# A change to a kernel

A Trainium2 kernel in raw Bass. Each change is traced through the code before it is run; then its result is given, and at the end why.

## The inputs

From the reference program:

~~~python
kernel_name = 'mk_gps_d2_gnn_r16_2d9c27'
~~~

The reference program's inputs, by name, type and shape:

~~~text
x: float32 [625, 1024]
src: int32 [20625]
dst: int32 [20625]
edge_type_8: int32 [20625]
L0_gnn_weight: float32 [8, 1024, 1024]
L0_gnn_root: float32 [1024, 1024]
L0_gnn_bias: float32 [1024]
L0_gnn_w_gate: float32 [2048, 1024]
L0_gnn_b_gate: float32 [1024]
L0_mix_W_qkv: float32 [3072, 1024]
L0_mix_b_qkv: float32 [3072]
L0_mix_W_proj: float32 [1024, 1024]
L0_mix_b_proj: float32 [1024]
L0_mix_proj_mat: float32 [64, 64]
L0_ffn_ln_g: float32 [1024]
L0_ffn_ln_b: float32 [1024]
L0_ffn_w1: float32 [256, 1024]
L0_ffn_w2: float32 [1024, 256]
L1_gnn_W: float32 [1024, 1024]
L1_gnn_b: float32 [1024]
L1_mix_Wq: float32 [1024, 1024]
L1_mix_bq: float32 [1024]
L1_mix_Wk: float32 [1024, 1024]
L1_mix_bk: float32 [1024]
L1_mix_Wv: float32 [1024, 1024]
L1_mix_bv: float32 [1024]
L1_mix_Wo: float32 [1024, 1024]
L1_mix_bo: float32 [1024]
L1_mix_P: float32 [64, 64]
L1_ffn_Wg_s: float32 [128, 1024]
L1_ffn_Wu_s: float32 [128, 1024]
L1_ffn_Wd_s: float32 [1024, 128]
L1_ffn_Wg: float32 [8, 128, 1024]
L1_ffn_Wu: float32 [8, 128, 1024]
L1_ffn_Wd: float32 [8, 1024, 128]
L1_ffn_Wr: float32 [8, 1024]
L1_ffn_rb: float32 [8]
~~~

## The kernel

This version passes the check below. Parts that the changes do not touch are left out, as marked.

~~~python
import itertools
import numpy as np
import concourse.bass as bass
from concourse import mybir
from concourse.alu_op_type import AluOpType as ALU
F32 = mybir.dt.float32
F32R = mybir.dt.float32r
F16 = mybir.dt.float16
BF16 = mybir.dt.bfloat16
I32 = mybir.dt.int32
I16 = mybir.dt.int16
U16 = mybir.dt.uint16
ACT = mybir.ActivationFunctionType
AX = mybir.AxisListType
NODES, D = 625, 1024
# ... lines 16 to 24 left out
NEXP = 8
# ... lines 26 to 41 left out
def build(nc, a, out):
    PE, DVE, ALE, POOL, SP = nc.tensor, nc.vector, nc.scalar, nc.gpsimd, nc.sync
    sems = {}
    def S(name):
        if name not in sems:
            sems[name] = nc.alloc_semaphore(name)
        return sems[name]
# ... lines 49 to 58 left out
    R_A = region(50176)
# ... lines 60 to 121 left out
    pre_t0 = nc.dram_tensor("pre_t0", [4, 4, 128, NODES], F32, kind="Internal").ap()
    pre_t = nc.dram_tensor("pre_t", [4, 4, 128, NODES], F32, kind="Internal").ap()
    cw_dram = nc.dram_tensor("cw_dram", [1, NEXP * NODES], F32, kind="Internal").ap()
# ... lines 125 to 202 left out
    def split_chunk(c, q, turn):
        POOL.wait_ge(S(f"landed{q % NST}"), 16 * turn)
        POOL.wait_ge(S("w_used"), c + 1)
        POOL.tensor_tensor(w_hi[:, q, :], w_stage[:, q % NST, :], zero[:].to_broadcast([128, 512]),
# ... lines 207 to 223 left out
    PIECES = [(0, slice(0, NODES)), (1, slice(0, NODES)), (2, slice(0, NODES)), (3, slice(0, 314)), (3, slice(314, NODES))]
# ... lines 225 to 262 left out
    for n in (xt_hi, xt_lo):
        DVE.tensor_copy(n[:, :, NODES:NP2], zero[:].unsqueeze(1).to_broadcast([128, KT, 1]))
    done = {"chunks": 0, "groups": 0}
    DVE.sem_inc(S("bank_free"), T)
# ... lines 267 to 359 left out
    def dense_to_pre(groups, bias0, side):
# ... lines 361 to 363 left out
        def load_bias(g):
            ALE.wait_ge(S("bank_free"), (g + g0) * T + T)
            r = bias0 + L0_ORDER[g]
            ALE.dma_start(bias_p[:], a["bias"][r:r + 1, :].to_broadcast([P, 512])).then_inc(S("b" + tag), 16)
# ... lines 368 to 376 left out
                DVE.tensor_tensor(ring[:, m, :], ps[0:P, m, :], bias_p[:], ALU.add).then_inc(S("bank_free"), 1)
        def evacuate_half(g, b, h):
# ... lines 379 to 387 left out
            hn = min(hn, NODES - h0)
# ... lines 389 to 560 left out
    def bucket_counts(evacuate):
# ... lines 562 to 581 left out
        for b in (0, half):
            DVE.tensor_tensor(key_hot[:, b:b + half], e_key[:].unsqueeze(1).to_broadcast([P, half, EC]),
                              iota16[0:P, b:b + half].unsqueeze(2).to_broadcast([P, half, EC]), ALU.is_equal)
# ... lines 585 to 626 left out
    def positions(evacuate):
        DVE.tensor_tensor(scan[:], scan[:], b_off[:].unsqueeze(2).to_broadcast([P, NBUCKET, EC]), ALU.add)
# ... lines 629 to 722 left out
    def beside(dense, evacuate, evacuate_half, load_bias):
# ... lines 724 to 744 left out
        mk_zero = sig(ALE.activation(adj[:].bitcast(F32), zero[0:P, :].to_broadcast([P, NBUCKET * NB // 2]), ACT.Copy), "act_step")
# ... lines 746 to 856 left out
    qt = at("a0_qt", [128, 2, NODES], F32, R_RING + 5120)
# ... lines 858 to 892 left out
    def sp_late(c):
# ... lines 894 to 905 left out
        if c == C_PROJ + 4:
            SP.dma_start(bias_p[:], a["bias"][B_PROJ0:B_PROJ0 + 2, :].rearrange("(o g) f -> o g f", o=1).to_broadcast(
                [P, 2, 512])).then_inc(S("ld_bp"), 16)
        if c == C_GATE + 4:
            SP.wait_ge(S("wq_done"), 2)
            SP.dma_start(lng[:], a["ln_g"].to_broadcast([P, D])).then_inc(S("ld_ln"), 16)
            SP.dma_start(lnb[:], a["ln_b"].to_broadcast([P, D])).then_inc(S("ld_ln"), 16)
# ... lines 913 to 943 left out
    def feed_act(k, n):
        ALE.wait_ge(S("feed_full"), n + 1)
        ALE.activation(xt_hi[:, k, 0:C1], ps[:, 5 + n % 2, 0:C1], ACT.Copy)
        ALE.activation(xt_hi[:, k, C1:NODES], ps[:, 7, 128 * (n % 2):128 * (n % 2) + P], ACT.Copy).then_inc(S("feed_hi"), 1)
    def feed_dve(k, n):
        DVE.wait_ge(S("feed_hi"), n + 1)
        DVE.tensor_tensor(xt_lo[:, k, 0:C1], ps[:, 5 + n % 2, 0:C1], xt_hi[:, k, 0:C1].bitcast(F32), ALU.subtract)
        DVE.tensor_tensor(xt_lo[:, k, C1:NODES], ps[:, 7, 128 * (n % 2):128 * (n % 2) + P],
                          xt_hi[:, k, C1:NODES].bitcast(F32), ALU.subtract).then_inc(S("feed_lo"), 1)
# ... lines 953 to 1046 left out
        ALE.activation(fview, fview, ACT.Exp, scale=att_scale, bias=eps_t[:]).then_inc(S("a0_E"), 1)
# ... lines 1048 to 1071 left out
    def counts_dve(r):
# ... lines 1073 to 1077 left out
        DVE.reciprocal(rcnt[:, 0:NODES], rcnt[:, 0:NODES]).then_inc(S("rcnt"), 1)
    def att_dve_front(r):
# ... lines 1080 to 1084 left out
        for i in range(2):
            DVE.tensor_tensor(qkf[:, i, 0:4, :].rearrange("p t (s f) -> p (t s) f", s=2),
                              ps[0:P, 5 + i, :].rearrange("p (t f) -> p t f", f=64),
                              mx[:, i, 0:8].unsqueeze(2).to_broadcast([P, 8, 64]), ALU.subtract)
        DVE.tensor_tensor(qkf[:, :, 4, :].rearrange("p i (s f) -> p i s f", s=2),
                          ps[0:P, 7, 0:256].rearrange("p (i s f) -> p i s f", i=2, f=64),
                          mx[:, :, 8:10].unsqueeze(3).to_broadcast([P, 2, 2, 64]), ALU.subtract).then_inc(S("a0_Bd"), 1)
        DVE.wait_ge(S("a0_C"), r + 1)
        DVE.tensor_copy(qft[:, C1:NODES], ps[:, 6, 0:P])
# ... lines 1094 to 1098 left out
    def att_dve_back(r, heads):
# ... lines 1100 to 1107 left out
        for bk, m0, n in parts:
            v_ = ps[0:P, bk, 0:130 * n].rearrange("p (t f) -> p t f", f=130)
            t_ = DVE.tensor_tensor(heads[:, m0:m0 + n, :].rearrange("p t (s f) -> p t s f", s=2),
                                   v_[:, :, 0:128].rearrange("p t (s f) -> p t s f", s=2),
                                   den[:, m0:m0 + n, :].unsqueeze(3).to_broadcast([P, n, 2, 64]), ALU.mult)
# ... lines 1113 to 1155 left out
                DVE.tensor_tensor(u_, u_, ps[0:P, m, :], ALU.add).then_inc(S("bank_free"), 1)
# ... lines 1157 to 1193 left out
        ALE.activation(wf, wf, ACT.Copy, scale=rgam[:, i:i + 1], bias=MAGIC).then_inc(S("w_round"), 1)
# ... lines 1195 to 1222 left out
        DVE.tensor_tensor(o, o, ps[0:P, m, :], ALU.add).then_inc(S("bank_free"), 1)
# ... lines 1224 to 1257 left out
        DVE.tensor_tensor(z[:, m, c], nat[:, m, c], ps[0:P, m, :], ALU.mult).then_inc(S("bank_free"), 1)
# ... lines 1259 to 1332 left out
    def find_rank(h, width, rank, beside=None):
# ... lines 1334 to 1395 left out
        for r in range(4):
# ... lines 1397 to 1400 left out
            DVE.tensor_tensor(q_hot8[:], q_top8[:].unsqueeze(1).to_broadcast([P, 15, 8]),
                              q_thr[:].unsqueeze(2).to_broadcast([P, 15, 8]), ALU.is_ge)
# ... lines 1403 to 1532 left out
    hqt = at("hqt", [128, KT, NODES], BF16, R_XN)
    gl = at("gl", [P, T, FFN0], F32, R_NAT)
    glq = at("glq", [P, T, FFN0], BF16, R_EXTRA)
    glt = at("glt", [128, FFN0 // 128, NODES], BF16, R_XN)
# ... lines 1537 to 1651 left out
    c_nat = at("c_nat", [P, T, NODES], F32, R_NAT)
# ... lines 1653 to 1693 left out
    def load_qk(h):
# ... lines 1695 to 1701 left out
        for i in range(2):
            SP.dma_start(qt_of(h)[:, i, 0:NODES], pre_t[2 * i + h // HALF, h % HALF]).then_inc(S(f"a1_qk{h % 2}"), 16)
# ... lines 1704 to 1729 left out
    def load_bias1(g):
        ALE.wait_ge(S("bank_free"), (g + g0) * T + T)
        r = B_PRE1 + L1_ORDER[g]
        ALE.dma_start(bias_l1[:], a["bias"][r:r + 1, :].to_broadcast([P, 512])).then_inc(S("ld_bl1"), 16)
# ... lines 1734 to 1761 left out
    ALE.dma_start(bias_o[:], a["bias"][B_PROJ1:B_PROJ1 + 2, :].rearrange("(o g) f -> o g f", o=1).to_broadcast(
# ... lines 1763 to 1899 left out
            DVE.tensor_tensor(o, ps[0:P, m, :], bias_l1[:], ALU.add).then_inc(S("bank_free"), 1)
    def evac_turned(g, b):
# ... lines 1902 to 1908 left out
        for m in pieces_of(b):
            DVE.wait_ge(S(f"stl1_{m}"), 16 * g + 16)
            for h, (h0, hn) in enumerate(EVEN):
                if b < 3 or m == 3 + h:
                    hn = min(hn, NODES - h0)
# ... lines 1914 to 1921 left out
    def att1_dve(s):
# ... lines 1923 to 1939 left out
        if s in D_STEP:
# ... lines 1941 to 1949 left out
            for bk, m0, n in parts:
                v_ = ps[0:P, bk, 0:130 * n].rearrange("p (t f) -> p t f", f=130)
                t_ = DVE.tensor_tensor(ao1[:, m0:m0 + n, h * 128:(h + 1) * 128].rearrange("p t (s f) -> p t s f", s=2),
                                       v_[:, :, 0:128].rearrange("p t (s f) -> p t s f", s=2),
                                       den[:, m0:m0 + n, :].unsqueeze(3).to_broadcast([P, n, 2, 64]), ALU.mult)
# ... lines 1955 to 1962 left out
        DVE.scalar_tensor_tensor(o, ps[0:P, m, :], dis[:, m:m + 1], o, ALU.mult, ALU.add).then_inc(S("bank_free"), 1)
    DVE.tensor_copy(c_nat[:], relation_counts(REL - 1).rearrange("p (t x) -> p t x", x=NB)[:, :, 0:NODES])
# ... lines 1965 to 1969 left out
    def ct_dve(k):
        DVE.wait_ge(S("ct_full"), k + 1)
        parts = ((ps[0:P, 5, 0:C1], slice(0, C1)), (ps[0:P, 6, 0:C2], slice(C1, NODES)))
# ... lines 1973 to 1978 left out
    def add_bias_o(g):
        DVE.wait_ge(S("ld_bo"), 16)
        o = x1[:, :, g * 512:(g + 1) * 512]
        DVE.tensor_tensor(o, o, bias_o[:, g, :].unsqueeze(1).to_broadcast([P, T, 512]), ALU.add)
# ... lines 1983 to 2017 left out
        DVE.tensor_tensor(o, o, ps[0:P, m, :], ALU.add).then_inc(S("bank_free"), 1)
# ... lines 2019 to 2038 left out
    mk = dma(rb[:], a["rb"].to_broadcast([P, NEXP]), "ld_wr")
# ... lines 2040 to 2082 left out
    cw_b = at("cw_b", [128, NEXP, NODES], F32, R_A)
    ht_routed = at("ht_routed", [128, NEXP, NODES], F32R, R_A)
    ht_shared = at("ht_shared", [128, NODES], F32R, R_EXTRA + 8192)
# ... lines 2086 to 2125 left out
        t_.then_inc(S("hid_turn"), 1)
    def beside_experts(g):
        def between(s, m):
            if g == 1 and m == T - 1 and s in (1, 3, 5):
                if s == 1:
                    turn_cw()
                else:
                    turn_hid(s // 2 - 1)
        return between
    for g in range(1, G_UP):
        dense_turned(g, c0, g0, g > 1, beside_experts(g))
    for c in range(4):
        PE.wait_ge(S("split_done"), NST + c0 + G_UP * KT + c + 1)
        for kk in range(2):
            k = 2 * c + kk
            for b in range(2):
                if k == 0:
                    PE.wait_ge(S("bank_free"), (G_UP + g0) * T + (3 if b == 0 else 5))
                f = slice(kk * 256 + b * 128, kk * 256 + b * 128 + 128)
                for h, (h0, hn) in enumerate(EVEN):
                    last = three(ps[:, 2 * b + h, 0:hn], w_hi[:, c, f], w_lo[:, c, f], xt_hi[:, k, h0:h0 + hn],
                                 xt_lo[:, k, h0:h0 + hn], k == 0, k == KT - 1)
                    if kk == 1 and (b, h) == (1, 1):
                        last.then_inc(S("w_used"), 1)
                    elif k == KT - 1 and (b, h) != (1, 0):
                        last.then_inc(S("bank_full"), 2)
    DVE.wait_ge(S("router"), 3)
    DVE.tensor_tensor(pr[:], ps[0:P, 5, 0:T * NEXP].rearrange("p (t e) -> p t e", t=T),
                      rb[:].unsqueeze(1).to_broadcast([P, T, NEXP]), ALU.add)
    mk = sig(DVE.drain(), "dve_step")
    wait(ALE, mk)
    mk = sig(ALE.activation(pr[:], pr[:], ACT.Sigmoid), "act_step")
    wait(DVE, mk)
    pj = pr[:].unsqueeze(2).to_broadcast([P, T, NEXP, NEXP])
    pe_ = pr[:].unsqueeze(3).to_broadcast([P, T, NEXP, NEXP])
    DVE.tensor_tensor(gt[:], pj, pe_, ALU.is_gt)
    DVE.tensor_tensor(eq[:], pj, pe_, ALU.is_equal)
    DVE.drain()
    DVE.tensor_tensor(eq[:], eq[:], below[:].unsqueeze(1).to_broadcast([P, T, NEXP, NEXP]), ALU.mult)
    DVE.drain()
    DVE.tensor_tensor(gt[:], gt[:], eq[:], ALU.add)
    DVE.drain()
    DVE.tensor_reduce(cw[:], gt[:], AX.X, ALU.add)
    DVE.drain()
    DVE.tensor_scalar(cw[:], cw[:], 2.0, None, ALU.is_lt)
    DVE.drain()
    DVE.tensor_tensor(cw[:], cw[:], pr[:], ALU.mult)
    DVE.drain()
    mk_cw = sig(DVE.drain(), "cw_nat")
    for m in range(T):
        s_ = sil[m % 4]
        blocks = ps[0:P, m, 0:4 * HID].rearrange("p (e w h) -> p e w h", w=2, h=HID)
        wait_bank(ALE, 0, m, c0, g0)
        if m >= 4:
            ALE.wait_ge(S("bank_free"), (g0 + 1) * T + m - 3)
        ALE.activation(s_[:], blocks[:, :, 0, :], ACT.Silu).then_inc(S("sil_done"), 1)
        DVE.wait_ge(S("sil_done"), m + 1)
        DVE.tensor_tensor(hid[:, m, :].rearrange("p (e h) -> p e h", e=2), s_[:], blocks[:, :, 1, :],
                          ALU.mult).then_inc(S("bank_free"), 1)
    def silu_turned(e):
        g, j = e // 2, e % 2
        ALE.wait_ge(S("w_used"), NSL + c0 + g * KT + (4 * j + 2 if e < NEXP else 4))
        ALE.wait_ge(S("bank_free"), (g + g0 + 1) * T + 2 * j)
        for h, (h0, hn) in enumerate(EVEN):
            hn = min(hn, NODES - h0)
            t_ = ALE.activation(sil_t[:, h0:h0 + hn], ps[:, h, 0:hn], ACT.Silu)
        t_.then_inc(S("bank_free"), 1)
    def times_up(e):
        g, j = e // 2, e % 2
        DVE.wait_ge(S("w_used"), NSL + c0 + g * KT + (4 * j + 4 if e < NEXP else 4))
        DVE.wait_ge(S("bank_free"), (g + g0 + 1) * T + 2 * j + 1)
        for h, (h0, hn) in enumerate(EVEN):
            hn = min(hn, NODES - h0)
            t_ = DVE.tensor_tensor(hid_t[:, e, h0:h0 + hn], sil_t[:, h0:h0 + hn], ps[:, 2 + h, 0:hn], ALU.mult)
            if h == 1 or j == 1 or e == NEXP:
                t_.then_inc(S("bank_free"), 1)
        if e == NEXP:
            DVE.wait_ge(S("bank_free"), (g + g0 + 1) * T + 3)
            DVE.sem_inc(S("bank_free"), 2)
    def weigh(e):
# ... lines 2206 to 2211 stand in the diff
        ALE.activation(ht_hi(e), hid_t[:, e, 0:NODES], ACT.Copy).then_inc(S("ht_high"), 1)
        DVE.wait_ge(S("ht_high"), e + 1)
        DVE.tensor_tensor(ht_lo[:, e, 0:NODES], hid_t[:, e, 0:NODES], ht_hi(e).bitcast(F32), ALU.subtract).then_inc(S("ht_low"), 1)
    silu_turned(2)
    DVE.wait_ge(S("cw_turn"), 1)
    DVE.tensor_copy(lgt[:, 0:C1], ps[0:NEXP, 4, 0:C1])
# ... lines 2218 to 2239 stand in the diff
    c0, g0 = done["chunks"], done["groups"]
    y = out.rearrange("(t p) d -> t p d", p=P)
    def down_part(h, experts, rows):
        for m in rows:
            for e in experts:
                c = c0 + h * (NEXP + 1) + e
                q = c % NSL
                if m == 0:
                    PE.wait_ge(S("split_done"), NST + c + 1)
                    PE.wait_ge(S("ht_low"), e + 1)
                if e == 0:
                    PE.wait_ge(S("bank_free"), (h + g0) * T + (m + 1 if h else (1, 1, 2, 3, 3)[m]))
                t_ = three(ps[0:P, m, :], ht_hi(e)[:, m * P:(m + 1) * P], ht_lo[:, e, m * P:(m + 1) * P],
                           w_hi[:, q, :], w_lo[:, q, :], e == 0, e == NEXP)
                if m == T - 1:
                    t_.then_inc(S("w_used"), 1)
                elif e == NEXP:
                    t_.then_inc(S("bank_full"), 1)
    for e in range(NEXP + 1):
        down_part(0, (e,), range(T))
    down_part(1, (0,), range(T))
    down_part(1, range(1, NEXP + 1), range(T))
    n_part = [0]
    for h in range(2):
        for m in range(T):
            if m < T - 1:
                DVE.wait_ge(S("bank_full"), (h + g0) * (T - 1) + m + 1)
            else:
                DVE.wait_ge(S("w_used"), NSL + c0 + (h + 1) * (NEXP + 1))
            cols = ((0, 512),) if (h, m) != (1, T - 1) else ((0, 256), (256, 512))
            for f, (b, e) in enumerate(cols):
                n_part[0] += 1
                o = x1[:, m, h * 512 + b:h * 512 + e]
                DVE.tensor_tensor(o, o, ps[0:P, m, b:e], ALU.add).then_inc(S("y_done"), 1)
                eng = (ALE, SP)[n_part[0] % 2]
                eng.wait_ge(S("y_done"), n_part[0])
                eng.dma_start(y[m, :, h * 512 + b:h * 512 + e], o).then_inc(S("st_out"), 16)
            if h == 0:
                DVE.wait_ge(S("y_done"), n_part[0])
                DVE.sem_inc(S("bank_free"), 1)
    for eng in (ALE, SP):
        eng.wait_ge(S("st_out"), 16 * n_part[0])
def kernel(**inputs):
    from concourse import bacc
    from concourse.bass_utils import run_bass_kernel_spmd
    v = {k: np.asarray(x) for k, x in inputs.items()}
    def chunks(wt):
        n = wt.shape[1] // 512
        return wt.reshape(KT, 128, n, 512).transpose(2, 0, 1, 3).reshape(n * KT, 128, 512)
    gate = v["L0_gnn_w_gate"]
    ups = np.stack([v["L1_ffn_Wg"], v["L1_ffn_Wu"]], axis=1).reshape(NEXP * 2 * HID, D).T
    shared = np.concatenate([v["L1_ffn_Wg_s"], v["L1_ffn_Wu_s"]], axis=0).T
    shared = shared.reshape(4, 2, 128, 2 * HID).transpose(0, 2, 1, 3).reshape(4, 128, 512)
    downs = np.concatenate([v["L1_ffn_Wd"], v["L1_ffn_Wd_s"][None]], axis=0)
    downs = downs.transpose(0, 2, 1).reshape(NEXP + 1, 128, 2, 512).transpose(2, 0, 1, 3).reshape(-1, 128, 512)
    stream = np.concatenate(
        [chunks(v["L0_gnn_root"]), chunks(gate[D:]), chunks(v["L0_mix_W_qkv"].T), chunks(v["L0_mix_W_proj"].T)]
        + [chunks(v["L0_gnn_weight"][r]) for r in range(REL)]
        + [chunks(gate[:D])]
        + [chunks(v[n].T) for n in ("L1_gnn_W", "L1_mix_Wq", "L1_mix_Wk", "L1_mix_Wv", "L1_mix_Wo")]
        + [chunks(ups), shared, downs])
    bias = np.concatenate([v[n] for n in ("L0_gnn_bias", "L0_gnn_b_gate", "L0_mix_b_qkv", "L0_mix_b_proj", "L1_gnn_b",
                                          "L1_mix_bq", "L1_mix_bk", "L1_mix_bv", "L1_mix_bo")]).reshape(NBIAS, 512)
    arrays = {
        "stream": stream, "bias": bias, "x": v["x"], "src": v["src"], "dst": v["dst"], "typ": v["edge_type_8"],
        "pm0": v["L0_mix_proj_mat"].T, "pm1": v["L1_mix_P"].T, "ln_g": v["L0_ffn_ln_g"][None], "ln_b": v["L0_ffn_ln_b"][None],
        "w1t": v["L0_ffn_w1"].T.reshape(KT, 128, FFN0).transpose(1, 0, 2),
        "w2t": v["L0_ffn_w2"].T.reshape(FFN0 // 128, 128, D).transpose(1, 0, 2),
        "wrt": v["L1_ffn_Wr"].T.reshape(KT, 128, NEXP).transpose(1, 0, 2), "rb": v["L1_ffn_rb"][None],
    }
    nc = bacc.Bacc("TRN2", target_bir_lowering=False, num_devices=1)
    feed, aps = {}, {}
    for k, x in arrays.items():
        feed["in_" + k] = np.ascontiguousarray(x)
        aps[k] = nc.dram_tensor("in_" + k, x.shape, mybir.dt.from_np(x.dtype), kind="ExternalInput").ap()
    out = nc.dram_tensor("out_x", [NODES, D], F32, kind="ExternalOutput").ap()
    build(nc, aps, out)
    r = run_bass_kernel_spmd(nc, [feed], core_ids=[0])
    return r.results[0]["out_x"]
~~~

## The check

Each version is built for the chip and then run in the instruction-level simulator with its race detector on. The run must end, and the outputs must be finite and agree with the reference within bounds. A version can fail by a data race, a semaphore race, a deadlock, NaN or inf, wrong values, a read of memory that it has not written, or a refusal by the build. The simulator fills memory that was never written with NaN and refuses most reads of bytes that still belong to an earlier tile. The race detector takes semaphore waits and drains, with what follows from them, as order. Queue order serves between TensorE's matmuls and transposes, except in the row-tile case below; on another engine it does not order a compute instruction's write after an earlier compute instruction's read, whatever the distance. It also counts as data races, when nothing orders them, two engines on one PSUM bank and 32-partition quadrant, reads included; two matmuls from different row tiles of one tiling mode into one bank and quadrant; and two Pool instructions in which different Q7 cores both read or both write the same 16 partitions, the cores being counted from each operand's start partition. A wait on an engine's compute instruction covers its earlier compute instructions. Most reads of SBUF or PSUM bytes last written under another tensor's name are refused, padding included.

## Change 1, to the kernel above

~~~diff
--- before.py
+++ after.py
@@ -2206,6 +2206,7 @@
         if e < 2:
             DVE.wait_ge(S("hid_copied"), e + 1)
         if e < NEXP:
+            DVE.wait_ge(S(f"cw_pair{e // 2}"), 16)
             DVE.tensor_tensor(hid_t[:, e, 0:NODES], hid_t[:, e, 0:NODES], cw_b[:, e, :], ALU.mult)
         DVE.drain().then_inc(S("ht_full"), 1)
         ALE.wait_ge(S("ht_full"), e + 1)
@@ -2218,22 +2219,25 @@
     DVE.tensor_copy(lgt[:, C1:NODES], ps[0:NEXP, 6, 384:384 + P]).then_inc(S("cw_copied"), 1)
     ALE.wait_ge(S("cw_copied"), 1)
     ALE.dma_start(cw_dram.rearrange("a (e n) -> (a e) n", e=NEXP), lgt[:, 0:NODES]).then_inc(S("cw_moved"), 16)
+    ALE.wait_ge(S("cw_moved"), 16)
+    for i in range(4):
+        ALE.dma_start(cw_b[:, 2 * i:2 * i + 2, :].rearrange("p e n -> p (e n)"),
+                      cw_dram[:, 2 * i * NODES:(2 * i + 2) * NODES].to_broadcast([128, 2 * NODES])).then_inc(S(f"cw_pair{i}"), 16)
     for e in range(2):
         ALE.wait_ge(S("hid_turn"), e + 1)
-        if e == 0:
-            ALE.wait_ge(S("cw_moved"), 16)
-            ALE.dma_start(cw_b[:].rearrange("p e n -> p (e n)"), cw_dram.to_broadcast([128, NEXP * NODES])).then_inc(S("cw_moved"), 16)
         ALE.activation(hid_t[:, e, 0:C1], ps[:, 5 + 2 * e, 0:C1], ACT.Copy)
         ALE.activation(hid_t[:, e, C1:NODES], ps[:, 6, 256 * e:256 * e + P], ACT.Copy).then_inc(S("hid_copied"), 1)
     times_up(2)
     silu_turned(3)
     times_up(3)
-    DVE.wait_ge(S("cw_moved"), 32)
-    for e in range(4, NEXP + 1):
+    for e, ready in ((4, (0, 1)), (5, (2, 3)), (6, (4,)), (7, (5, 6))):
         silu_turned(e)
-        for r in {4: (0, 1), 5: (2, 3), 6: (4,), 7: (5,), 8: (6, 7)}[e]:
+        for r in ready:
             weigh(r)
         times_up(e)
+    weigh(NEXP - 1)
+    silu_turned(NEXP)
+    times_up(NEXP)
     weigh(NEXP)
     done["chunks"] += G_UP * KT + 4
     done["groups"] += G_UP + 1
~~~

### Trace

Step 1. The hunks in order.
- Hunk 1, in `weigh`: for e < NEXP a DVE wait on `cw_pair{e // 2}` at 16 is put before the multiply of `hid_t[:, e]` by `cw_b[:, e]`.
- Hunk 2a: after the `cw_dram` store, ALE waits `cw_moved` 16 and issues four DMAs into `cw_b[:, 2i:2i+2, :]`, one semaphore `cw_pair0..3` each.
- Hunk 2b: the single `cw_b` DMA inside the `hid_turn` loop goes, and with it the second `cw_moved` increment and DVE's wait for 32.
- Hunk 2c: the expert loop runs e = 4..7 with weighs (0,1), (2,3), (4), (5,6). Then come `weigh(7)`, `silu_turned(8)`, `times_up(8)`, `weigh(8)`. Touched: `hid_t`, `sil_t`, `ht_hi`, `ht_lo`, banks 0-3, `bank_free`.

Step 2. Shapes of the pair DMAs. For i = 0 the source is `cw_dram[:, 0:1250]`, for i = 3 it is `cw_dram[:, 7500:8750]` if 2*i*NODES is misread. Computed properly, 2*3*625 = 3750, so i = 3 takes 3750:5000, which ends exactly at NEXP*NODES = 5000; the 7500 figure is withdrawn. The destination is two planes of 625, flattened to 1250 contiguous elements per partition, matching the broadcast [128, 1250]. The four pieces cover all eight planes without overlap, at 5000 bytes apiece.

Step 3. Is the `cw_dram` read ordered after its write? The store carries `.then_inc(S("cw_moved"), 16)`, and `ALE.wait_ge(S("cw_moved"), 16)` stands in front of the first pair DMA. The Trainium skill's DMA page says that only the full 16 means the data landed, and that is the value waited for. One DMA per pair semaphore also avoids the shared-semaphore hazard on that page.

Step 4. The pair DMAs no longer follow `hid_turn` 1. Could an old reader of R_A be exposed? They still follow `cw_copied`, which follows DVE's `cw_turn` wait, so earlier DVE work and PE work up to `turn_cw` is covered. What the removed wait added was PE work between s = 1 and s = 3: expert matmuls on `xt_hi`, `xt_lo` and weight slots, plus `turn_hid(0)`. `turn_hid(1)` still ran after the old DMA could start, so `hid` was not protected by it. The placement of other R_A tenants is in left-out lines; nothing printed shows an exposed reader.

Step 5. `ht_routed` shares R_A with `cw_b`, both [128, NEXP, NODES] of 4-byte elements. Can `ht_hi(e)` destroy a weight not yet read, or collide with a DMA? For e = 0, DVE waits `cw_pair0`, multiplies, drains with `ht_full`, and ALE waits `ht_full` 1 before writing `ht_hi(0)`. Assuming `ht_hi(e)` is plane e (its body is not printed), it covers just the plane consumed; plane 1 stays `cw_b` until `weigh(1)`. The same holds at e = 7 with `cw_pair3`. Order and names agree.

Step 6. Semaphore progress with `silu_turned(8)` moved later. For g = 3, with base B = (g0+4)*T, `silu_turned(6)` raises `bank_free` to B+1, `times_up(6)` to B+2, `silu_turned(7)` to B+3, `times_up(7)` to B+5. The shared matmuls wait for B+3 and B+5; `silu_turned(8)` waits for B+5, then reaches B+6, and `times_up(8)` goes to B+8 and adds 2, giving B+10. `weigh(7)` needs only `times_up(7)` and `cw_pair3`, so ALE's `ht_full` 8 wait before `silu_turned(8)` can be met. No cycle arises, and `sil_t` reuse stays ordered by these waits. `ht_full`, `ht_high` and `ht_low` still count in order 0..8.

Step 7. Each `weigh(e)` now sits at a new distance from the `times_up(e)` that wrote `hid_t[:, e]`, both on DVE. Is there a drain between? The only drain is the one inside `weigh`, after its multiply.
- e = 2, 3: written before the loop; `weigh(0)` and `weigh(1)` drain before `weigh(2)`.
- e = 4: `times_up(4)`, then `weigh(2)` and `weigh(3)` drain, then `weigh(4)`.
- e = 5: `times_up(5)`, `weigh(4)` drains, then `weigh(5)`.
- e = 6: `times_up(6)`, `weigh(5)` drains, then `weigh(6)`.
- e = 7: the loop's last trip is `silu_turned(7)`, `weigh(5)`, `weigh(6)`, `times_up(7)`. The next DVE work is `weigh(7)`.

Step 8. The e = 7 case in full. `times_up(7)` ends with two instructions, `DVE.tensor_tensor(hid_t[:, e, h0:h0 + hn], sil_t[...], ps[0:..., 2 + h ...])` in effect for h = 0 and 1, each incrementing `bank_free`. Its `if e == NEXP` wait is not taken. In `weigh(7)` the `hid_copied` wait is skipped, `cw_pair3` is waited for, and `DVE.tensor_tensor(hid_t[:, e, 0:NODES], hid_t[:, e, 0:NODES], cw_b[:, e, :], ALU.mult)` reads all 625 columns at once. Does `cw_pair3` order it? Its DMA was issued before `silu_turned(3)` and waits on nothing from `times_up(7)`. No DVE wait consumes the `bank_free` values B+4 or B+5 there. The h = 1 write is thus directly followed by a dependent read. The skill's VectorE page says that the per-op DRAIN does not make a same-engine read-after-write safe. The old order had `weigh(6)`, with its drain, between `times_up(7)` and `weigh(7)`.

Step 9. `weigh(8)` directly follows `times_up(8)`, but has no multiply: its first DVE act is the drain, and ALE waits on that. `PE` takes `ht_low` as before. Nothing further.

Step 10. Weighing. The DMA split and the semaphore counts hold on the printed lines; the earlier R_A write is the only other uncertainty. The read of `hid_t[:, 7]` right behind its unfinished writes is unordered on every schedule, so the race detector is expected to stop at `weigh(7)`: a data race.

Verdict before the run: it fails with a data race (chance of passing: 4 in 100).

### Result

The version failed with a data race.

~~~text
RaceCondition: Single-core race (core 0)
READ(hid_t_17852) without proper synchronization with prior op WRITE(hid_t_17852) which is DVE instruction #2614, but this READ is only synchronized with DVE instructions through #2612.
Prior Instruction I-18984 : DVE TensorTensor wait:S[bank_free]>=233 out=[dt.float32@hid_t_17852_set+4382:[[5634, 128], [1, 314]]] in=[dt.float32@sil_t_17857_set:[[626, 128], [1, 314]], dt.float32@ps_set+1024:[[4096, 128], [1, 314]]] op=AluOpType.mult  update:S[bank_free]++1
Current Instruction I-18987 : DVE TensorTensor wait:S[cw_pair3]>=16 out=[dt.float32@hid_t_17852_set+4382:[[5634, 128], [1, 625]]] in=[dt.float32@hid_t_17852_set+4382:[[5634, 128], [1, 625]], dt.float32@cw_b_17854_set+4375:[[5000, 128], [1, 625]]] op=AluOpType.mult 
~~~

## Trying a fix

Step 8 found this fault. The READ is the multiply in `weigh(7)` (plane 7, offset 4382, 625 columns). The WRITE, #2614, is the h = 0 product of `times_up(7)`: 314 columns from bank 2, waiting for 233 = B+3 with B = 230. Only #2612 is covered.

~~~diff
--- before.py
+++ after.py
@@ -2236,4 +2236,5 @@
             weigh(r)
         times_up(e)
+    DVE.drain()
     weigh(NEXP - 1)
     silu_turned(NEXP)
~~~

The drain stands behind both products of `times_up(7)` and in front of the multiply, so all 625 columns are finished. It changes no semaphore count and no space. Every other multiplying `weigh` has an earlier `weigh`'s drain in between, and `weigh(8)` begins with its own. A fault after `weigh(7)`, in the moved `silu_turned(8)` or the down matmuls, could have been hidden, but the counts 235, 236, 238 and 240 fit. Chance of passing: 93 in 100.

The patched version passed the check.

The run confirms that a drain between `times_up(7)` and `weigh(7)` is enough for the check; the patched version was not run on a chip. It cures the fault and keeps the whole change. The forecast's "Every other multiplying `weigh` has an earlier `weigh`'s drain in between" is false for `weigh(0)` and does not carry the order for `weigh(1)`: their planes come from ALE copies, ordered by `hid_copied`. No other printed `weigh` needs mending.

## Why change 1 failed

The deciding rule is that queue order on DVE does not order a read after an earlier write. It comes from the Trainium skill's VectorE page, and the race detector enforces it. Before the change `weigh(6)`, with its own `DVE.drain()`, protected plane 7.

Chip harm is unsettled: the page says that one intervening DVE op removes staleness, and the h = 1 product intervenes for the pair named. Nothing intervenes for the h = 1 product itself, whose columns the same multiply also reads.

The trace in hindsight. Step 7 has a false sentence, without effect on the verdict: it opens by saying that each `weigh(e)` sits at a new distance from its `times_up(e)`. Only e = 6 and e = 7 do; for e = 2 to 5 and 8 the old order put the same `weigh` and `times_up` calls between, and planes 0 and 1 are written by ALE copies, not by `times_up`. Step 8 decided the case. It stresses the h = 1 write, while the message names the h = 0 write; the same lines leave both unordered.

The `bank_free` sums of step 6 and step 7's list of which `weigh` drains before which hold. Step 5 rested on the unprinted body of `ht_hi`, and step 4 on unprinted tenants of R_A, so step 10 is wrong to call the earlier R_A write the only other uncertainty. The patched version keeps the early `cw_pair` DMAs and the new order, so in the simulator both doubts close.

To carry over. When a reordering of calls changes what stands between a DVE producer and its DVE consumer, check which drain or wait formerly ordered them, and whether one that covers the producer, rather than only another operand, still does.
